# A change to a kernel

A Trainium2 kernel in Tile. Each change is traced through the code before it is run; then its result is given, and at the end why.

## The inputs

From the reference program:

~~~python
kernel_name = 'mk_macaron_d2_jaxref_r8_e0b0c8'
~~~

The reference program's inputs, by name, type and shape:

~~~text
L0_attn_x: float32 [4, 512, 128]
L0_attn_wq: float32 [128, 128]
L0_attn_wk: float32 [128, 128]
L0_attn_wv: float32 [128, 128]
L0_attn_out_w: float32 [128, 128]
L0_attn_out_b: float32 [128]
L0_ffn_q_node_w: float32 [15, 128]
L0_ffn_q_node_b: float32 [15]
L0_ffn_q_w1: float32 [16, 128, 64]
L0_ffn_q_b1: float32 [16, 64]
L0_ffn_q_w2: float32 [16, 64, 128]
L0_ffn_q_b2: float32 [16, 128]
L0_ffn_k_node_w: float32 [15, 128]
L0_ffn_k_node_b: float32 [15]
L0_ffn_k_w1: float32 [16, 128, 64]
L0_ffn_k_b1: float32 [16, 64]
L0_ffn_k_w2: float32 [16, 64, 128]
L0_ffn_k_b2: float32 [16, 128]
L0_ffn_v_node_w: float32 [15, 128]
L0_ffn_v_node_b: float32 [15]
L0_ffn_v_w1: float32 [16, 128, 64]
L0_ffn_v_b1: float32 [16, 64]
L0_ffn_v_w2: float32 [16, 64, 128]
L0_ffn_v_b2: float32 [16, 128]
L1_attn_norm_w: float32 [128]
L1_attn_W_in: float32 [128, 512]
L1_attn_conv_w: float32 [256, 4]
L1_attn_conv_b: float32 [256]
L1_attn_W_x: float32 [256, 96]
L1_attn_W_dt: float32 [64, 256]
L1_attn_b_dt: float32 [256]
L1_attn_A_log: float32 [256, 16]
L1_attn_D: float32 [256]
L1_attn_W_out: float32 [256, 128]
L1_ffn_gate_w: float32 [8, 128]
L1_ffn_gate_bias: float32 [8]
L1_ffn_w1: float32 [8, 256, 128]
L1_ffn_w2: float32 [8, 128, 256]
L1_ffn_w3: float32 [8, 256, 128]
L1_ffn_sw1: float32 [256, 128]
L1_ffn_sw2: float32 [128, 256]
L1_ffn_sw3: float32 [256, 128]
~~~

## The kernel

This version passes the check below.

~~~python
from contextlib import ExitStack
import ml_dtypes
import numpy as np
import concourse.bacc as bacc
import concourse.bass as bass
import concourse.tile as tile
from concourse import mybir
from concourse._compat import with_exitstack
from concourse.bass import ts
from concourse.bass_utils import run_bass_kernel_spmd
F32 = mybir.dt.float32
F32R = mybir.dt.float32r
BF16 = mybir.dt.bfloat16
I32 = mybir.dt.int32
AF = mybir.ActivationFunctionType
ALU = mybir.AluOpType
AX = mybir.AxisListType
P = 128
B, S, D = 4, 512, 128
NT = S // P
EPS = 1e-5
LEAVES, LEAF_W, DEPTH = 16, 64, 4
NODES = LEAVES - 1
NCH = LEAVES * LEAF_W // P
TREES = 3
ALL_LEAVES = TREES * LEAVES
CONST_ROW = TREES * NODES
ONES_ROW = ALL_LEAVES
LEAF_LO = 64
OFF = 2.0**100
K2 = 15
HEADS, HD = 16, 8
HALF = HEADS // 2
FAR = 2.0**100
R_BIAS, R_HH, R_LH, R_HL, R_MAX = 0, 24, 56, 88, 120
EXPERTS, INTER = 8, 256
NST, RANK = 16, 64
DIN = 256
CH = P // NST
@with_exitstack
def macaron(ctx: ExitStack, tc: tile.TileContext, t: dict, stages: int = 6):
    nc = tc.nc
    const = ctx.enter_context(tc.tile_pool(name="const", bufs=1))
    wp = ctx.enter_context(tc.tile_pool(name="work", bufs=1))
    pmm = ctx.enter_context(tc.tile_pool(name="pmm", bufs=6, space=bass.MemoryType.PSUM))
    pac = ctx.enter_context(tc.tile_pool(name="pac", bufs=2, space=bass.MemoryType.PSUM))
    def mm_tile():
        return pmm.tile([P, S], F32, tag="mm", name="mm")
    def ac_tile():
        return pac.tile([P, S], F32, tag="ac", name="ac")
    def tiny(shape, tag, bufs=2, dtype=F32):
        return wp.tile(shape, dtype, tag=tag, name=tag, bufs=bufs)
    def k2(name, dtype=F32):
        return wp.tile([P, S], dtype, tag="k2", name=name, bufs=K2)
    def k4(name, shape=(2, S), dtype=F32):
        return wp.tile([P, *shape], dtype, tag="k4", name=name, bufs=6)
    def k8(name, shape, dtype=F32):
        return wp.tile([P, *shape], dtype, tag="k8", name=name, bufs=5)
    def w4(name, shape=(2, S), dtype=F32R):
        return wp.tile([P, *shape], dtype, tag="w4", name=name, bufs=8)
    def w4s(name, shape=(2, S), dtype=F32R):
        return wp.tile([P, *shape], dtype, tag="w4s", name=name, bufs=4)
    def load(name, engine, dtype=F32):
        src = t[name]
        dst = const.tile(list(src.shape), dtype, tag=f"c_{name}", name=f"c_{name}")
        engine.dma_start(out=dst, in_=src)
        return dst
    def move(out, in_):
        nc.sync.dma_start(out=out.bitcast(F32), in_=in_.bitcast(F32))
    def flat(a):
        return a if len(a.shape) == 2 else a.rearrange("p a b -> p (a b)")
    def split(hi, lo, src, by=None):
        nc.scalar.copy(hi, src)
        (by or nc.gpsimd).tensor_sub(lo, src, hi)
    def load_split(name, src, shape, alloc_hi, alloc_lo, engine, by=None):
        raw = k4("stage", shape)
        engine.dma_start(out=raw, in_=src)
        split(alloc_hi, alloc_lo, raw, by)
    def const_split(name, engine):
        src = t[name]
        hi = const.tile(list(src.shape), F32R, tag=f"h_{name}", name=f"h_{name}")
        lo = const.tile(list(src.shape), F32R, tag=f"l_{name}", name=f"l_{name}")
        load_split(name, src, list(src.shape)[1:], hi, lo, engine)
        return hi, lo
    def mm3(ps, lhs, rhs, start=True, stop=True):
        (lh, ll), (rh, rl) = lhs, rhs
        nc.tensor.matmul(ps, lhsT=lh, rhs=rl, start=start, stop=False)
        nc.tensor.matmul(ps, lhsT=ll, rhs=rh, start=False, stop=False)
        nc.tensor.matmul(ps, lhsT=lh, rhs=rh, start=False, stop=stop)
    x = []
    for b in range(B):
        xb = const.tile([P, NT, D], F32, tag=f"x{b}", name=f"x{b}")
        x.append(xb)
    nc.sync.dma_start(out=x[0], in_=t["x"][0].rearrange("(n p) d -> p n d", p=P))
    ident = load("ident", nc.scalar)
    small = load("small", nc.scalar)
    nodes = const_split("nodes", nc.scalar)
    leafpath = load("leafpath", nc.scalar, BF16)
    path = load("path", nc.scalar, BF16)
    at = {}
    col = 0
    for name, n in SMALL:
        at[name] = small[:, col : col + n]
        col += n
    b1 = tiny([TREES * NCH, P], "b1", 1)
    nc.scalar.dma_start(out=b1, in_=t["fff_b1"])
    for k in range(3):
        part = tiny([TREES * NCH, P], f"b1_{k}", 1, BF16)
        nc.vector.tensor_copy(part, b1)
        nc.scalar.dma_start(out=path[ONES_ROW + k : ONES_ROW + k + 1, :, :], in_=part)
        if k < 2:
            nc.vector.tensor_sub(b1, b1, part)
    fw1, fw2 = [], []
    for k in range(TREES):
        for lst, n, shape in ((fw1, "fff_w1", [NCH * P]), (fw2, "fff_w2", [NCH, D])):
            weight = w4s if k == 2 else w4
            hi, lo = weight(f"{n}_{k}h", shape), weight(f"{n}_{k}l", shape)
            load_split(n, t[f"{n}_{k}"], shape, hi, lo, nc.sync, nc.vector if k == 0 else None)
            lst.append((hi, lo))
        if k == 0:
            for b in range(1, B):
                nc.sync.dma_start(out=x[b], in_=t["x"][b].rearrange("(n p) d -> p n d", p=P))
    raw = k4("stage", [TREES, D])
    nc.sync.dma_start(out=raw, in_=t["fff_b2"])
    fb2 = const.tile([P, TREES, D], F32R, tag="fb2", name="fb2")
    nc.scalar.copy(fb2, raw)
    nc.vector.tensor_sub(fb2[LEAF_LO:], raw[LEAF_LO:], fb2[LEAF_LO:])
    rope = load("rope", nc.gpsimd)
    aw = [const_split(f"attn_w{k}", nc.gpsimd) for k in range(5)]
    out_w = load("out_w", nc.gpsimd)
    out_b = load("out_b", nc.gpsimd)
    later = load("later", nc.gpsimd, BF16)
    later_t = load("later_t", nc.gpsimd, BF16)
    ident_h = load("ident_h", nc.gpsimd, BF16)
    gate_w = const_split("gate_w", nc.gpsimd)
    lower = load("lower", nc.gpsimd)
    w_in = const_split("w_in", nc.gpsimd)
    w_x = load("w_x", nc.gpsimd)
    w_dt = load("w_dt", nc.gpsimd)
    w_out = load("w_out", nc.gpsimd)
    gather = load("gather", nc.gpsimd)
    bc = load("bc", nc.gpsimd)
    spread_r = const.tile([P, CH, P], F32R, tag="spread_r", name="spread_r")
    raw = k4("stage", [CH, P])
    nc.gpsimd.dma_start(out=raw, in_=t["spread"])
    nc.scalar.copy(spread_r, raw)
    def inverse_root(out, in_, eps):
        shape = list(out.shape)
        v, y, s = tiny(shape, "ir_v"), tiny(shape, "ir_y"), tiny(shape, "ir_s")
        nc.vector.tensor_scalar_add(v, in_, eps)
        nc.vector.tensor_scalar(
            y.bitcast(I32), v.bitcast(I32), -0.5, float(0x5F3759DF), ALU.mult, ALU.add
        )
        for k in range(3):
            nc.vector.tensor_mul(s, y, y)
            nc.vector.scalar_tensor_tensor(s, s, -0.5, v, ALU.mult, ALU.mult)
            nc.vector.scalar_tensor_tensor(out if k == 2 else y, s, 1.5, y, ALU.add, ALU.mult)
    def stats(b):
        st = tiny([P, NT, 6], "bn")
        mv = tiny([P, NT, 2], "mv")
        for i in range(NT):
            nc.vector.bn_stats(st[:, i, :], x[b][:, i, :])
        for i in range(NT):
            nc.vector.bn_aggr(mv[:, i, :], st[:, i, :])
        rstd = tiny([P, NT], "rstd")
        inverse_root(rstd, mv[:, :, 1], EPS)
        return mv, rstd
    def layer_norm(b, mv, rstd):
        ln = k2("ln")
        for i in range(NT):
            nc.gpsimd.tensor_scalar(
                ln[:, ts(i, P)], x[b][:, i, :], mv[:, i, 0:1], rstd[:, i : i + 1], ALU.subtract, ALU.mult
            )
        return ln
    def transposed(src):
        ps = mm_tile()
        for i in range(NT):
            nc.tensor.transpose(ps[:, ts(i, P)], src[:, ts(i, P)], ident)
        return ps
    def features(src, scale=None):
        ps = transposed(src)
        hi = wp.tile([P, S], F32R, tag="xh", name="xh", bufs=2)
        lo = wp.tile([P, S], F32R, tag="xl", name="xl", bufs=2)
        if scale is None:
            nc.scalar.copy(hi, ps)
            nc.vector.tensor_sub(lo, ps, hi)
        else:
            nc.scalar.mul(hi, ps, scale)
            nc.vector.scalar_tensor_tensor(lo, ps, scale, hi, ALU.mult, ALU.subtract)
        return hi, lo
    def tree_layer(b):
        mv, rstd = stats(b)
        xn = features(layer_norm(b, mv, rstd))
        ps = mm_tile()
        mm3(ps, nodes, xn)
        bits = wp.tile([P, S], BF16, tag="bits", name="bits", bufs=2)
        nc.vector.tensor_scalar(bits, ps, at["node_b"], 0.0, ALU.add, ALU.is_ge)
        ps = mm_tile()
        nc.tensor.matmul(ps, lhsT=leafpath, rhs=bits, start=True, stop=True)
        miss = wp.tile([P, S], BF16, tag="miss", name="miss", bufs=2)
        nc.vector.tensor_scalar(miss, ps, 0.0, None, ALU.not_equal)
        sel = wp.tile([P, S], F32R, tag="sel", name="sel", bufs=1)
        nc.vector.tensor_scalar(sel, ps, 0.0, None, ALU.is_equal)
        qk = []
        v = None
        for k in range(TREES):
            acc = ac_tile()
            for c in range(NCH):
                ps = mm_tile()
                mm3(ps, [m[:, ts(c, P)] for m in fw1[k]], xn, stop=False)
                nc.tensor.matmul(ps, lhsT=path[:, k * NCH + c, :], rhs=miss, start=False, stop=True)
                h = k2("hh", F32R), k2("hl", F32R)
                nc.scalar.activation(h[0], ps, AF.Relu)
                nc.vector.scalar_tensor_tensor(h[1], ps, 0.0, h[0], ALU.max, ALU.subtract)
                mm3(acc, [m[:, c, :] for m in fw2[k]], h, start=(c == 0), stop=False)
            nc.tensor.matmul(acc, lhsT=fb2[:, k, :], rhs=sel, start=False, stop=True)
            if k < 2:
                hi = k2("qkh", F32R)
                lo = k2("qkl", F32R)
                scale = D**-0.5 if k == 0 else 1.0
                nc.scalar.mul(hi, acc, scale)
                nc.vector.scalar_tensor_tensor(lo, acc, scale, hi, ALU.mult, ALU.subtract)
                qk.append((hi, lo))
            else:
                vf, v = k2("vf"), k2("v")
                nc.scalar.copy(vf, acc)
                nc.vector.tensor_copy(v, transposed(vf))
        out = ac_tile()
        den, nmx = tiny([P, NT], "den"), tiny([P, NT], "nmx")
        for i in range(NT):
            ps = mm_tile()
            mm3(ps, [m[:, ts(i, P)] for m in qk[0]], qk[1])
            nc.vector.tensor_reduce(nmx[:, i : i + 1], ps, AX.X, ALU.max, negate=True)
            p = k2("p")
            nc.scalar.activation(
                p, ps, AF.Exp, bias=nmx[:, i : i + 1], accum_out=den[:, i : i + 1]
            )
            pt = k2("pT")
            (nc.vector.tensor_copy if i % 2 else nc.scalar.copy)(pt, transposed(p))
            for j in range(NT):
                nc.tensor.matmul(
                    out[:, ts(i, P)],
                    lhsT=pt[:, ts(j, P)],
                    rhs=v[:, ts(j, P)],
                    start=(j == 0),
                    stop=(j == NT - 1),
                )
            half = tiny([P, 1], "half")
            nc.vector.reciprocal(half, den[:, i : i + 1])
            nc.vector.tensor_scalar_mul(half, half, 0.5)
            nc.vector.scalar_tensor_tensor(
                x[b][:, i, :], out[:, ts(i, P)], half, x[b][:, i, :], ALU.mult, ALU.add
            )
    def head_consts():
        qs, ks = [], []
        for n, lst, name in ((4, qs, "q_bias"), (2, ks, "k_bias")):
            for u in range(n):
                stack = k4("stack", dtype=F32R)
                nc.gpsimd.memset(stack.bitcast(F32), 1.0)
                for g in range(2):
                    raw = k2("bias")
                    nc.sync.dma_start(out=raw[:R_HH], in_=t[name][u % 2, g])
                    nc.scalar.copy(stack[:R_HH, g, :], raw[:R_HH])
                lst.append(stack)
        vv = k8("vv", (NT, HEADS, 32))
        nc.gpsimd.memset(vv, 0.0)
        nc.gpsimd.memset(vv[:, :, :, HD : HD + 1], 1.0)
        return qs, ks, vv
    def head_layer(b, consts):
        all_qs, ks, vv = consts
        mv, rstd = stats(b)
        xn = features(layer_norm(b, mv, rstd))
        nc.gpsimd.tensor_add(x[b], x[b], out_b.unsqueeze(1).to_broadcast([P, NT, D]))
        parts = []
        for k in range(2):
            r = [k2("rot"), k2("rot")]
            for m in range(2):
                ps = mm_tile()
                mm3(ps, aw[2 * k + m], xn)
                nc.vector.tensor_mul(r[m], ps, rope[:, m, :])
            nc.gpsimd.tensor_add(r[0], r[0], r[1])
            scale = HD**-0.5 if k == 0 else 1.0
            hi, lo = k2("rh", F32R), k2("rl", F32R)
            nc.scalar.mul(hi, r[0], scale)
            nc.vector.scalar_tensor_tensor(lo, r[0], scale, hi, ALU.mult, ALU.subtract)
            parts.append((hi, lo))
        (qh, ql), (kh, kl) = parts
        ps = mm_tile()
        for i in range(NT):
            mm3(ps[:, ts(i, P)], [m[:, ts(i, P)] for m in xn], aw[4])
        nc.scalar.copy(
            vv[:, :, :, :HD], ps.rearrange("p (n h d) -> p n h d", n=NT, h=HEADS)
        )
        o = k2("o")
        for u in range(2):
            qs = all_qs[b % 2 * 2 + u]
            half = slice(u * 64, u * 64 + 64)
            for row, q, k in ((R_HH, qh, kh), (R_LH, ql, kh), (R_HL, qh, kl)):
                move(ks[u][row : row + 32], k[half])
                move(qs[row : row + 32], q[half])
            km = []
            for g in range(2):
                m = k8("km", (4, S), F32R)
                for j in range(4):
                    nc.gpsimd.tensor_scalar(
                        m[:, j, :], ks[u][:, g, :], at["head"][:, j : j + 1], None, ALU.mult
                    )
                km.append(m)
            nmx = tiny([P, NT, HALF], "hmax")
            for g in range(2):
                for i in range(NT):
                    kw = (i + 1) * P
                    each = (4, 2, 1, 1)[i]
                    for j0 in range(0, 4, each):
                        view = mm_tile()[:, : each * kw].rearrange("p (h k) -> p h k", h=each)
                        for n in range(each):
                            nc.tensor.matmul(
                                view[:, n, :],
                                lhsT=qs[:R_MAX, g, ts(i, P)],
                                rhs=km[g][:R_MAX, j0 + n, :kw],
                                start=True,
                                stop=False,
                            )
                            nc.tensor.matmul(
                                view[:, n, i * P :], lhsT=ident_h, rhs=later, start=False, stop=True
                            )
                        out = nmx.rearrange("p n (j g) -> p n j g", g=2)[:, i, j0 : j0 + each, g]
                        nc.vector.tensor_reduce(out, view, AX.X, ALU.max, negate=True)
            ps = ac_tile()
            for i in range(NT):
                nc.tensor.transpose(ps[:HALF, ts(i, P)], nmx[:, i, :], ident)
            mh, ml = k2("mh", F32R), k2("ml", F32R)
            nc.scalar.copy(mh[:HALF], ps[:HALF])
            nc.vector.tensor_sub(ml[:HALF], ps[:HALF], mh[:HALF])
            move(qs[R_MAX : R_MAX + 4], mh[:HALF])
            move(qs[R_MAX + 4 :], ml[:HALF])
            for g in range(2):
                acc = ac_tile()
                for kt in range(NT):
                    n = S - kt * P
                    prob = []
                    each = (1, 1, 2, 4)[kt]
                    for j0 in range(0, 4, each):
                        view = mm_tile()[:, : each * n].rearrange("p (h k) -> p h k", h=each)
                        for j in range(each):
                            nc.tensor.matmul(
                                view[:, j, :],
                                lhsT=km[g][:, j0 + j, ts(kt, P)],
                                rhs=qs[:, g, kt * P :],
                                start=True,
                                stop=False,
                            )
                            nc.tensor.matmul(
                                view[:, j, :P], lhsT=ident_h, rhs=later_t, start=False, stop=True
                            )
                        pt = k2("pt")[:, : each * n].rearrange("p (h k) -> p h k", h=each)
                        nc.scalar.activation(pt, view, AF.Exp)
                        prob += [pt[:, j, :] for j in range(each)]
                    for j in range(4):
                        h = u * HALF + 2 * j + g
                        nc.tensor.matmul(
                            acc[32 * j : 32 * j + 32, kt * P :],
                            lhsT=vv[:, kt, h, :],
                            rhs=prob[j],
                            start=(kt == 0),
                            stop=(kt == NT - 1),
                        )
                mixed = k2("mixed")
                nc.scalar.copy(mixed, acc)
                ps = transposed(mixed).rearrange("p (n j c) -> p n j c", n=NT, j=4)
                rden = tiny([P, NT, 4], "rden")
                nc.vector.reciprocal(rden, ps[:, :, :, HD])
                view = o.rearrange("p (n u j g d) -> p n u j g d", n=NT, u=2, j=4, g=2)
                nc.vector.tensor_mul(
                    view[:, :, u, :, g, :],
                    ps[:, :, :, :HD],
                    rden.unsqueeze(3).to_broadcast([P, NT, 4, HD]),
                )
        oT = k2("oT")
        nc.scalar.copy(oT, transposed(o))
        ps = ac_tile()
        for i in range(NT):
            nc.tensor.matmul(ps[:, ts(i, P)], lhsT=oT[:, ts(i, P)], rhs=out_w, start=True, stop=True)
        nc.vector.tensor_add(flat(x[b]), flat(x[b]), ps)
    def split_experts():
        for e in range(0, EXPERTS + 1, 2):
            n = min(2, EXPERTS + 1 - e)
            hi, lo = k8("moe_h", [2, 2 * INTER], F32R), k8("moe_l", [2, 2 * INTER], F32R)
            load_split(
                "moe", t["moe_w13"][:, e : e + n, :], [n, 2 * INTER], hi[:, :n], lo[:, :n], nc.sync
            )
            for k, part in enumerate((hi, lo)):
                move(t["moe_parts"][:, k, e : e + n, :], part[:, :n])
    def expert_seconds():
        w2 = []
        for k in range(3):
            n = 2 if k == 2 else 8
            w = tiny([P, n, D], "moe_w2", 1) if k == 2 else k8("moe_w2", [n, D])
            nc.sync.dma_start(out=w, in_=t["moe_w2"][:, 8 * k : 8 * k + n, :])
            w2 += [w[:, c, :] for c in range(n)]
        return w2
    def expert_firsts(e):
        n = min(2, EXPERTS + 1 - e)
        parts = []
        for k in range(2):
            w = w4s("moe_w13", (2, 2 * INTER))
            move(w[:, :n], t["moe_parts"][:, k, e : e + n, :])
            parts.append(w)
        return [[w[:, k, :] for w in parts] for k in range(n)]
    def expert_layer(b, w2, last):
        mv, rstd = stats(b)
        xn = features(layer_norm(b, mv, rstd))
        E = EXPERTS
        ps = ac_tile()
        mm3(ps[:E], gate_w, xn)
        lgT = k2("lgT")
        nc.scalar.copy(lgT[:E], ps[:E])
        ps = ac_tile()
        for i in range(NT):
            nc.tensor.transpose(ps[:, ts(i, E)], lgT[:E, ts(i, P)], ident[:E, :E])
        lg = ps[:, : NT * E].rearrange("p (n e) -> p n e", e=E)
        def g(name, shape):
            return tiny([P, *shape], f"g_{name}", 1)
        top, tot = g("top", [NT]), g("tot", [NT])
        ex, sc, bi, rank = (g(n, [NT, E]) for n in ("ex", "sc", "bi", "rank"))
        comb = tiny([P, NT, E], "comb")
        gt, eq = g("gt", [NT, E, E]), g("eq", [NT, E, E])
        def over(a):
            return a.unsqueeze(2).to_broadcast([P, NT, E])
        nc.vector.tensor_reduce(top, lg, AX.X, ALU.max)
        nc.vector.tensor_sub(ex, lg, over(top))
        nc.scalar.activation(ex, ex, AF.Exp)
        nc.vector.tensor_reduce(tot, ex, AX.X, ALU.add)
        nc.vector.reciprocal(tot, tot)
        nc.vector.tensor_mul(sc, ex, over(tot))
        nc.vector.tensor_add(bi, sc, at["gate_b"].unsqueeze(1).to_broadcast([P, NT, E]))
        other = bi.unsqueeze(2).to_broadcast([P, NT, E, E])
        own = bi.unsqueeze(3).to_broadcast([P, NT, E, E])
        nc.vector.tensor_tensor(gt, other, own, ALU.is_gt)
        nc.vector.tensor_tensor(eq, other, own, ALU.is_equal)
        nc.vector.tensor_mul(eq, eq, lower.unsqueeze(1).to_broadcast([P, NT, E, E]))
        nc.vector.tensor_add(gt, gt, eq)
        nc.vector.tensor_reduce(rank, gt, AX.X, ALU.add)
        nc.vector.tensor_scalar(rank, rank, 1.5, 0.25, ALU.is_lt, ALU.mult)
        nc.vector.tensor_mul(comb, rank, sc)
        w13 = []
        for e in range(E + 1):
            if e % 2 == 0:
                w13 += expert_firsts(e)
            h = []
            for c in range(2):
                ps1, ps3 = mm_tile(), mm_tile()
                mm3(ps1, [m[:, ts(c, P)] for m in w13[e]], xn)
                mm3(ps3, [m[:, ts(2 + c, P)] for m in w13[e]], xn)
                u = k2("u")
                nc.scalar.activation(u, ps1, AF.Tanh, scale=0.5)
                nc.vector.scalar_tensor_tensor(u, u, 1.0, ps1, ALU.add, ALU.mult)
                nc.vector.tensor_mul(u, u, ps3)
                h.append(u)
            acc = ac_tile()
            for i in range(NT):
                for c in range(2):
                    nc.tensor.matmul(
                        acc[:, ts(i, P)],
                        lhsT=h[c][:, ts(i, P)],
                        rhs=w2[e * 2 + c],
                        start=(c == 0),
                        stop=(c == 1),
                    )
            if e < E:
                y = k2("y")
                nc.vector.tensor_mul(
                    y.rearrange("p (n d) -> p n d", n=NT),
                    acc.rearrange("p (n d) -> p n d", n=NT),
                    comb[:, :, e : e + 1].to_broadcast([P, NT, D]),
                )
                nc.gpsimd.tensor_add(flat(x[b]), flat(x[b]), y)
            else:
                nc.vector.scalar_tensor_tensor(
                    flat(x[b]), acc, 0.25, flat(x[b]), ALU.mult, ALU.add
                )
        if last:
            store(b)
    def state_consts():
        A = const.tile([P, 2 * NST], F32, tag="A", name="A")
        nc.scalar.activation(A, at["A_log"], AF.Exp)
        nc.vector.tensor_scalar_mul(A, A, -1.0)
        taps = const.tile([P, 10], F32, tag="taps", name="taps")
        nc.vector.tensor_scalar_mul(taps, at["conv"], 0.5)
        nc.vector.tensor_scalar_mul(w_out, w_out, 0.5)
        return A, taps
    def state_layer(b, consts):
        A, taps = consts
        mv, rstd = stats(b)
        rms = tiny([P, NT], "rms")
        nc.vector.tensor_mul(rms, rstd, rstd)
        nc.vector.tensor_mul(rms, rms, mv[:, :, 1])
        inverse_root(rms, rms, EPS)
        ln = layer_norm(b, mv, rstd)
        nc.gpsimd.tensor_add(flat(x[b]), flat(x[b]), ln)
        hid = k2("hid")
        for i in range(NT):
            nc.gpsimd.tensor_scalar(
                hid[:, ts(i, P)], ln[:, ts(i, P)], rms[:, i : i + 1], None, ALU.mult
            )
        xn = features(hid, at["norm_w"])
        xs, sz, conv = (w4(n, dtype=F32) for n in ("xs", "sz", "conv"))
        for c in range(2):
            ps = mm_tile()
            mm3(ps, [m[:, ts(c, P)] for m in w_in], xn)
            tap = taps[:, c * 4 : c * 4 + 4]
            cv = conv[:, c, :]
            nc.vector.tensor_scalar(cv, ps, tap[:, 3:4], taps[:, 8 + c : 9 + c], ALU.mult, ALU.add)
            for k in range(1, 4):
                nc.vector.scalar_tensor_tensor(
                    cv[:, k:], ps[:, : S - k], tap[:, 3 - k : 4 - k], cv[:, k:], ALU.mult, ALU.add
                )
        nc.scalar.activation(xs, conv, AF.Tanh)
        nc.vector.scalar_tensor_tensor(xs, xs, 1.0, conv, ALU.add, ALU.mult)
        for c in range(2):
            ps = mm_tile()
            mm3(ps, [m[:, ts(2 + c, P)] for m in w_in], xn)
            nc.scalar.activation(sz[:, c, :], ps, AF.Tanh, scale=0.5)
            nc.vector.scalar_tensor_tensor(sz[:, c, :], sz[:, c, :], 1.0, ps, ALU.add, ALU.mult)
        ps = mm_tile()
        for c in range(2):
            nc.tensor.matmul(ps, lhsT=w_x[:, c, :], rhs=xs[:, c, :], start=(c == 0), stop=(c == 1))
        xd = k2("xd")
        nc.scalar.copy(xd, ps)
        bcs = w4("bcs", dtype=F32)
        for k in range(2):
            ps = mm_tile()
            nc.tensor.matmul(ps, lhsT=bc[:, k, :], rhs=xd, start=True, stop=True)
            nc.scalar.copy(bcs[:, k, :], ps)
        e, u, pos, dt = (w4(n, dtype=F32) for n in ("e", "u", "pos", "dt"))
        for c in range(2):
            ps = mm_tile()
            nc.tensor.matmul(ps, lhsT=w_dt[:, ts(c, P)], rhs=xd, start=True, stop=True)
            b_dt = at["b_dt"][:, c : c + 1]
            nc.scalar.activation(e[:, c, :], ps, AF.Abs, bias=b_dt)
            nc.vector.tensor_scalar(pos[:, c, :], ps, b_dt, 0.0, ALU.add, ALU.max)
        nc.scalar.activation(e, e, AF.Exp, scale=-1.0)
        nc.vector.tensor_scalar_add(u, e, 1.0)
        nc.scalar.activation(dt, u, AF.Ln)
        nc.vector.scalar_tensor_tensor(u, u, 1.0, e, ALU.subtract, ALU.subtract)
        nc.gpsimd.tensor_sub(pos, pos, u)
        nc.vector.tensor_add(dt, dt, pos)
        dtx = e
        nc.gpsimd.tensor_mul(dtx, dt, xs)
        stacks = []
        for c in range(2):
            stack = k8("stack", (2, 2, S), F32R)
            for m, src in enumerate((dt, dtx)):
                lo = k2("lo", dtype=F32R)
                for k, half in enumerate((slice(0, 64), slice(64, P))):
                    nc.scalar.copy(stack[half, m, k, :], src[half, c, :])
                    nc.gpsimd.tensor_sub(lo[half], src[half, c, :], stack[half, m, k, :])
                move(stack[64:, m, 0, :], lo[:64])
                move(stack[:64, m, 1, :], lo[64:])
            stacks.append(stack)
        ps_y = []
        for c in range(2):
            acc = ac_tile()
            for a in range(4):
                hcs = []
                for g in range(4):
                    tl = 4 * g + a
                    k = c * NST + tl
                    ps = [mm_tile(), mm_tile()]
                    for m in range(2):
                        nc.tensor.matmul(
                            ps[m],
                            lhsT=spread_r[:, tl % CH, :],
                            rhs=stacks[c][:, m, tl // CH, :],
                            start=True,
                            stop=True,
                        )
                    dA, dBx, hs = k2("dA"), k2("dBx"), k2("hs")
                    nc.scalar.activation(dA, ps[0], AF.Exp, scale=A[:, k : k + 1])
                    nc.vector.tensor_mul(dBx, ps[1], bcs[:, 0, :])
                    nc.vector.tensor_tensor_scan(hs, dA, dBx, 0.0, ALU.mult, ALU.add)
                    nc.gpsimd.tensor_mul(hs, hs, bcs[:, 1, :])
                    hcs.append(hs)
                for g in range(4):
                    nc.tensor.matmul(
                        acc[32 * g : 32 * g + 32, :],
                        lhsT=gather[:, a, :],
                        rhs=hcs[g],
                        start=(a == 0),
                        stop=(a == 3),
                    )
            ps_y.append(acc)
            nc.vector.scalar_tensor_tensor(
                xs[:, c, :], xs[:, c, :], at["D"][:, c : c + 1], acc, ALU.mult, ALU.add
            )
            nc.gpsimd.tensor_mul(xs[:, c, :], xs[:, c, :], sz[:, c, :])
        ps = ac_tile()
        for i in range(NT):
            for c in range(2):
                nc.tensor.matmul(
                    ps[:, ts(i, P)],
                    lhsT=xs[:, c, ts(i, P)],
                    rhs=w_out[:, c, :],
                    start=(c == 0),
                    stop=(c == 1),
                )
        nc.vector.tensor_add(flat(x[b]), flat(x[b]), ps)
    def store(b):
        nc.sync.dma_start(out=t["out"][b].rearrange("(n p) d -> p n d", p=P), in_=x[b])
    def each(f, *args):
        for b in range(B):
            f(b, *args)
    w2 = None
    for layer in range(stages):
        if layer in (0, 2):
            each(tree_layer)
        elif layer == 1:
            split_experts()
            each(head_layer, head_consts())
        elif layer == 3:
            w2 = expert_seconds()
            each(expert_layer, w2, False)
        elif layer == 4:
            each(state_layer, state_consts())
        else:
            each(expert_layer, w2, True)
    if stages < 6:
        each(store)
SMALL = [
    ("node_b", 1),
    ("gate_b", EXPERTS),
    ("norm_w", 1),
    ("head", 4),
    ("conv", 10),
    ("b_dt", 2),
    ("A_log", 2 * NST),
    ("D", 2),
]
def _head_rows():
    rows = []
    for u in range(2):
        for j in range(4):
            for d in range(HD):
                for g in range(2):
                    rows.append((u * HALF + 2 * j + g) * HD + d)
    return np.array(rows)
def _rounded(v):
    m, e = np.frexp(np.asarray(v, np.float64))
    return np.ldexp(np.rint(m * 4096) / 4096, e)
def _constants():
    f = np.float32
    path = np.zeros((P, TREES * NCH, P), f)
    leafpath = np.zeros((P, P), f)
    leafpath[CONST_ROW, ALL_LEAVES:LEAF_LO] = 1.0
    leafpath[CONST_ROW, LEAF_LO + ALL_LEAVES :] = 1.0
    for k in range(TREES):
        for leaf in range(LEAVES):
            node = 0
            n, cols = k * NCH + leaf // 2, slice(leaf % 2 * LEAF_W, (leaf % 2 + 1) * LEAF_W)
            path[k * LEAVES + leaf, n, cols] = -OFF
            for d in range(DEPTH):
                right = leaf >> (DEPTH - 1 - d) & 1
                for base in (0, LEAF_LO):
                    leafpath[k * NODES + node, base + k * LEAVES + leaf] += -1.0 if right else 1.0
                    leafpath[CONST_ROW, base + k * LEAVES + leaf] += right
                node = 2 * node + 1 + right
    rows = _head_rows()
    half = D // 2
    freqs = f(1.0) / f(10000.0) ** (np.arange(half, dtype=f) / f(half))
    ang = freqs[:, None] * np.arange(S, dtype=f)[None, :]
    sin, cos = np.sin(ang), np.cos(ang)
    rope = np.stack([np.concatenate([cos, cos]), np.concatenate([-sin, sin])], axis=1)[rows]
    pos = np.arange(S, dtype=np.float64)
    q_bias = np.zeros((2, 2, R_HH, S), np.float64)
    k_bias = np.zeros((2, 2, R_HH, S), np.float64)
    for c in range(6):
        k_bias[:, :, 4 * c : 4 * c + 4] = pos if c in (0, 3) else 1.0
    for h in range(HEADS):
        u, j, g = h // HALF, h % HALF // 2, h % 2
        slope = np.float64(f(2.0 ** (-8.0 * (h + 1) / HEADS)))
        up = _rounded(slope)
        for c, part in ((0, up), (3, slope - up)):
            q_bias[u, g, 4 * c + j] = part
            lost = -part * pos
            q_bias[u, g, 4 * (c + 1) + j] = _rounded(lost)
            q_bias[u, g, 4 * (c + 2) + j] = lost - _rounded(lost)
    row = np.arange(P)
    of_row = np.where((row < R_HH) | (row >= R_MAX), row % 4, (row - R_HH) % 32 // HD)
    head = (of_row[:, None] == np.arange(4)).astype(f)
    k_after_q = np.triu(np.full((P, P), -FAR, f), 1)
    lower = np.tril(np.ones((EXPERTS, EXPERTS), f), -1)
    spread = np.zeros((P, CH, P), f)
    gather = np.zeros((P, 4, 32), f)
    bc = np.zeros((P, 2, P), f)
    for p in range(P):
        for tl in range(CH):
            for base in (0, 64):
                spread[base + tl * CH + p // NST, tl, p] = 1.0
        for a in range(4):
            gather[p, a, a * CH + p // NST] = 1.0
        for k in range(2):
            bc[RANK + k * NST + p % NST, k, p] = 1.0
    return {
        "ident": np.eye(P, dtype=f),
        "ident_h": np.eye(P, dtype=ml_dtypes.bfloat16),
        "path": path.astype(ml_dtypes.bfloat16),
        "leafpath": leafpath.astype(ml_dtypes.bfloat16),
        "rope": rope.astype(f),
        "q_bias": q_bias.astype(f),
        "k_bias": k_bias.astype(f),
        "later": k_after_q.astype(ml_dtypes.bfloat16),
        "later_t": k_after_q.T.astype(ml_dtypes.bfloat16),
        "lower": np.broadcast_to(lower, (P, EXPERTS, EXPERTS)),
        "spread": spread,
        "gather": gather,
        "bc": bc,
    }, head
def _arrays(a):
    f = np.float32
    def padded(m, rows, cols):
        out = np.zeros((rows, cols), f)
        out[: m.shape[0], : m.shape[1]] = m
        return out
    def by_chunk(v):
        return v.reshape(-1, P, *v.shape[1:]).swapaxes(0, 1)
    arrays, head = _constants()
    arrays["x"] = a["L0_attn_x"]
    fff = {n: [a[f"L0_ffn_{k}_{n}"] for k in "qkv"] for n in ("node_w", "node_b", "w1", "b1", "w2", "b2")}
    arrays["nodes"] = padded(np.concatenate(fff["node_w"]).T, P, P)
    fb2 = np.zeros((P, TREES, D), f)
    for k in range(TREES):
        arrays[f"fff_w1_{k}"] = fff["w1"][k].transpose(1, 0, 2).reshape(D, LEAVES * LEAF_W)
        arrays[f"fff_w2_{k}"] = by_chunk(fff["w2"][k].reshape(LEAVES * LEAF_W, D))
        for base in (0, LEAF_LO):
            fb2[base + k * LEAVES : base + (k + 1) * LEAVES, k] = fff["b2"][k]
    arrays["fff_b2"] = fb2
    arrays["fff_b1"] = np.concatenate([v.reshape(-1, P) for v in fff["b1"]])
    rows = _head_rows()
    for k, n in enumerate(("wq", "wk")):
        w = a[f"L0_attn_{n}"]
        arrays[f"attn_w{2 * k}"] = w[rows].T
        arrays[f"attn_w{2 * k + 1}"] = w[(rows + D // 2) % D].T
    arrays["attn_w4"] = a["L0_attn_wv"].T
    arrays["out_w"] = a["L0_attn_out_w"].T
    arrays["out_b"] = np.broadcast_to(a["L0_attn_out_b"], (P, D))
    arrays["gate_w"] = a["L1_ffn_gate_w"].T
    w13 = [np.concatenate([a[f"L1_ffn_w{n}"], a[f"L1_ffn_sw{n}"][None]]) for n in "13"]
    arrays["moe_w13"] = np.concatenate(w13, axis=1).transpose(2, 0, 1)
    w2 = np.concatenate([a["L1_ffn_w2"], a["L1_ffn_sw2"][None]])
    arrays["moe_w2"] = by_chunk(w2.transpose(0, 2, 1).reshape(-1, D))
    arrays["w_in"] = a["L1_attn_W_in"]
    arrays["w_x"] = by_chunk(padded(a["L1_attn_W_x"], DIN, P))
    arrays["w_dt"] = padded(a["L1_attn_W_dt"], P, DIN)
    arrays["w_out"] = by_chunk(a["L1_attn_W_out"])
    parts = {
        "node_b": padded(np.concatenate(fff["node_b"])[:, None], P, 1),
        "gate_b": np.broadcast_to(a["L1_ffn_gate_bias"], (P, EXPERTS)),
        "norm_w": a["L1_attn_norm_w"][:, None],
        "head": head,
        "conv": np.concatenate(
            [by_chunk(a["L1_attn_conv_w"]).reshape(P, -1), by_chunk(a["L1_attn_conv_b"])], axis=1
        ),
        "b_dt": by_chunk(a["L1_attn_b_dt"]),
        "A_log": by_chunk(a["L1_attn_A_log"].reshape(-1)),
        "D": by_chunk(a["L1_attn_D"]),
    }
    assert all(parts[n].shape == (P, k) for n, k in SMALL)
    arrays["small"] = np.concatenate([parts[n] for n, _ in SMALL], axis=1)
    return {n: np.ascontiguousarray(v) for n, v in arrays.items()}
def build(arrays, stages=6):
    nc = bacc.Bacc("TRN2", target_bir_lowering=False, num_devices=1)
    t = {
        n: nc.dram_tensor(f"in_{n}", v.shape, mybir.dt.from_np(v.dtype), kind="ExternalInput").ap()
        for n, v in arrays.items()
    }
    t["moe_parts"] = nc.dram_tensor("moe_parts", (P, 2, EXPERTS + 1, 2 * INTER), F32R).ap()
    t["out"] = nc.dram_tensor("out", (B, S, D), F32, kind="ExternalOutput").ap()
    with tile.TileContext(nc) as tc:
        macaron(tc, t, stages)
    return nc
def kernel(**inputs):
    arrays = _arrays({n: np.asarray(v) for n, v in inputs.items()})
    nc = build(arrays)
    r = run_bass_kernel_spmd(nc, [{f"in_{n}": v for n, v in arrays.items()}], core_ids=[0])
    return r.results[0]["out"]
~~~

## The check

Each version is built for the chip and then run in the instruction-level simulator with its race detector on. The run must end, and the outputs must be finite and agree with the reference within bounds. A version can fail by a data race, a semaphore race, a deadlock, NaN or inf, wrong values, a read of memory that it has not written, or a refusal by the build. The simulator fills memory that was never written with NaN and refuses most reads of bytes that still belong to an earlier tile. Tile gives a tile its slot at its first write; tiles of one tag take their slots in the order in which the code first writes them, while other ready work may be reordered; a deadlock over slots is found when the kernel is built.

## Change 1, to the kernel above

~~~diff
--- before.py
+++ after.py
@@ -162,14 +162,15 @@
             nc.vector.bn_stats(st[:, i, :], x[b][:, i, :])
         for i in range(NT):
             nc.vector.bn_aggr(mv[:, i, :], st[:, i, :])
-        rstd = tiny([P, NT], "rstd")
+        rstd, shift = tiny([P, NT], "rstd"), tiny([P, NT], "shift")
         inverse_root(rstd, mv[:, :, 1], EPS)
-        return mv, rstd
-    def layer_norm(b, mv, rstd):
+        nc.vector.scalar_tensor_tensor(shift, mv[:, :, 0], -1.0, rstd, ALU.mult, ALU.mult)
+        return mv[:, :, 1], rstd, shift
+    def layer_norm(b, rstd, shift):
         ln = k2("ln")
         for i in range(NT):
             nc.gpsimd.tensor_scalar(
-                ln[:, ts(i, P)], x[b][:, i, :], mv[:, i, 0:1], rstd[:, i : i + 1], ALU.subtract, ALU.mult
+                ln[:, ts(i, P)], x[b][:, i, :], rstd[:, i : i + 1], shift[:, i : i + 1], ALU.mult, ALU.add
             )
         return ln
     def transposed(src):
@@ -189,8 +190,8 @@
             nc.vector.scalar_tensor_tensor(lo, ps, scale, hi, ALU.mult, ALU.subtract)
         return hi, lo
     def tree_layer(b):
-        mv, rstd = stats(b)
-        xn = features(layer_norm(b, mv, rstd))
+        var, rstd, shift = stats(b)
+        xn = features(layer_norm(b, rstd, shift))
         ps = mm_tile()
         mm3(ps, nodes, xn)
         bits = wp.tile([P, S], BF16, tag="bits", name="bits", bufs=2)
@@ -268,8 +269,8 @@
         return qs, ks, vv
     def head_layer(b, consts):
         all_qs, ks, vv = consts
-        mv, rstd = stats(b)
-        xn = features(layer_norm(b, mv, rstd))
+        var, rstd, shift = stats(b)
+        xn = features(layer_norm(b, rstd, shift))
         nc.gpsimd.tensor_add(x[b], x[b], out_b.unsqueeze(1).to_broadcast([P, NT, D]))
         parts = []
         for k in range(2):
@@ -303,7 +304,7 @@
                 m = k8("km", (4, S), F32R)
                 for j in range(4):
                     nc.gpsimd.tensor_scalar(
-                        m[:, j, :], ks[u][:, g, :], at["head"][:, j : j + 1], None, ALU.mult
+                        m[:, j, :], ks[u][:, g, :], at["head"][:, j : j + 1], 0.0, ALU.mult, ALU.add
                     )
                 km.append(m)
             nmx = tiny([P, NT, HALF], "hmax")
@@ -348,13 +349,19 @@
                                 lhsT=km[g][:, j0 + j, ts(kt, P)],
                                 rhs=qs[:, g, kt * P :],
                                 start=True,
-                                stop=False,
-                            )
-                            nc.tensor.matmul(
-                                view[:, j, :P], lhsT=ident_h, rhs=later_t, start=False, stop=True
+                                stop=True,
                             )
                         pt = k2("pt")[:, : each * n].rearrange("p (h k) -> p h k", h=each)
                         nc.scalar.activation(pt, view, AF.Exp)
+                        nc.gpsimd.affine_select(
+                            out=pt[:, :, :P],
+                            in_=pt[:, :, :P],
+                            pattern=[[0, each], [1, P]],
+                            compare_op=ALU.is_ge,
+                            fill=0.0,
+                            base=0,
+                            channel_multiplier=-1,
+                        )
                         prob += [pt[:, j, :] for j in range(each)]
                     for j in range(4):
                         h = u * HALF + 2 * j + g
@@ -408,8 +415,8 @@
             parts.append(w)
         return [[w[:, k, :] for w in parts] for k in range(n)]
     def expert_layer(b, w2, last):
-        mv, rstd = stats(b)
-        xn = features(layer_norm(b, mv, rstd))
+        var, rstd, shift = stats(b)
+        xn = features(layer_norm(b, rstd, shift))
         E = EXPERTS
         ps = ac_tile()
         mm3(ps[:E], gate_w, xn)
@@ -491,17 +498,17 @@
         return A, taps
     def state_layer(b, consts):
         A, taps = consts
-        mv, rstd = stats(b)
+        var, rstd, shift = stats(b)
         rms = tiny([P, NT], "rms")
         nc.vector.tensor_mul(rms, rstd, rstd)
-        nc.vector.tensor_mul(rms, rms, mv[:, :, 1])
+        nc.vector.tensor_mul(rms, rms, var)
         inverse_root(rms, rms, EPS)
-        ln = layer_norm(b, mv, rstd)
+        ln = layer_norm(b, rstd, shift)
         nc.gpsimd.tensor_add(flat(x[b]), flat(x[b]), ln)
         hid = k2("hid")
         for i in range(NT):
             nc.gpsimd.tensor_scalar(
-                hid[:, ts(i, P)], ln[:, ts(i, P)], rms[:, i : i + 1], None, ALU.mult
+                hid[:, ts(i, P)], ln[:, ts(i, P)], rms[:, i : i + 1], 0.0, ALU.mult, ALU.add
             )
         xn = features(hid, at["norm_w"])
         xs, sz, conv = (w4(n, dtype=F32) for n in ("xs", "sz", "conv"))
~~~

### Trace

**Step 1. Hunks in order.**
- `stats`: adds a [P, NT] tile `shift` (tag "shift", bufs 2). It returns `mv[:, :, 1]`, `rstd`, `shift`.
- `layer_norm`: the gpsimd `tensor_scalar` becomes x * rstd + shift.
- `tree_layer`, `head_layer`, `expert_layer`: new unpacking only.
- `head_layer`, `km`: the head mask product gains `0.0, ALU.add`.
- `head_layer`, second score pass: the matmul adding `later_t` is gone, and the first matmul takes `stop=True`. A gpsimd `affine_select` on `pt[:, :, :P]` follows the Exp. Tag k2 and the PSUM tag mm are touched.
- `state_layer`: `mv[:, :, 1]` becomes `var`, and the `hid` product gains `0.0, ALU.add`.

**Step 2. Is `shift` right and written in time?** The line is `scalar_tensor_tensor(shift, mv[:, :, 0], -1.0, rstd, ALU.mult, ALU.mult)`, that is (mean * -1) * rstd. Then x * rstd - mean * rstd equals (x - mean) * rstd. It stands after `inverse_root(rstd, ...)`, whose k == 2 trip writes `rstd`. Shapes are [128, 4] against [128, 4], with a stride of 2 on the mean. Rounding differs by about one fp32 ulp of the mean term, which is small for a residual stream of moderate mean. Value and order hold.

**Step 3. Slots of the small tiles.** "shift" costs 2 * 16 data bytes per partition; even with padding to 128 B it is a few hundred bytes. The growth is small. In `state_layer`, `var` is a view of the current `mv` tile. The next "mv" allocation comes with the next `stats`, and a tile is released only after all its accessors, so the view is still live at `tensor_mul(rms, rms, var)`. No cycle arises.

**Step 4. Two-op gpsimd forms.** The operands of `layer_norm` are [P, 1] fp32 scalars, both in SBUF and both of one dtype. In `km`, scalar one is a [P, 1] pointer and scalar two an immediate 0.0, and the output is F32R in SBUF. Adding 0.0 leaves every value except that -0.0 may turn to +0.0. No PSUM operand appears. `ks` rows are all written: `memset(stack.bitcast(F32), 1.0)` covers 128 rows, and the copies and moves cover rows 0 to 119. Both forms close.

**Step 5. Accumulation flags after the removed matmul.** For kt = 0, `each` = 1 and n = 512, so one full-bank group starts and stops. For kt = 2, `each` = 2 and n = 256: j = 0 writes columns 0..255 and j = 1 writes 256..511, each with `start=True, stop=True`. The second start clears written-bits over the bank but not data, and nothing accumulates into j = 0 later. For kt = 3, four groups of 128 behave likewise. The Exp reads data only.

**Step 6. Is the select's geometry causal?** In this pass lhsT is `km[g][:, j0 + j, ts(kt, P)]`, so the output partition is key p. The free index f is a query starting at kt * 128. The removed `later_t` is the transpose of `np.triu(-FAR, 1)`, with entries at row > column, so it masked p > f. The select computes 0 + 0 * h + 1 * f - p and keeps where this is >= 0. For p = 0 all are kept; for p = 64 columns 64..127 are kept; for p = 127 only column 127. For kt = 3 with `each` = 4 the pattern [[0, 4], [1, 128]] matches the view [128, 4, 128]. For kt = 0 it is [[0, 1], [1, 128]] over a view [128, 1, 512] cut to 128 columns. The geometry is equal.

**Step 7. Engine and order of the select.** `pt` comes from tag k2 in SBUF, so gpsimd may touch it. Its input and output are the same elements. The Exp writes before it and the matmuls with `rhs=prob[j]` read after it; Tile tracks both through the tile accesses. The k2 ring has 15 slots. At kt = 0 four `pt` tiles are live beside, for u = 0, two rh/rl pairs and `o`; the number of live tiles does not change from the old code, so no new slot wait appears.

**Step 8. What values does Exp now see above the diagonal?** Before, the argument there held -2^100 and Exp gave 0. Now the argument is raw score + bias - row maximum. The maximum comes from the first pass, which still adds `later`, so it covers permitted keys only and does not bound future keys. Can the bias grow large?

`q_bias` holds `part` against `k_bias` = pos, plus `-part * pos` against 1.0, so the bias is slope * (k - q). For a future key it is positive. Slope of head h is 2^(-8(h+1)/16). For h = 0 (u = 0, j = 0, g = 0) this is 0.70711. Within the diagonal block the largest k - q is 127, giving 89.80; 126 gives 89.10; 125 gives 88.39. Head 1 has slope 0.5, giving 63.5.

**Step 9. Does that overflow fp32?** The largest finite fp32 corresponds to exp(88.72). For query 0 of the sequence, the only permitted key is key 0, so the subtracted maximum is s(0,0) with bias 0. At key 127 the argument is 89.80 + s(0,127) - s(0,0). It overflows unless s(0,127) is at least 1.08 below s(0,0). Query 0 with key 126 and query 1 with key 127 sit at 89.10. There are 4 batches and 4 diagonal blocks. Small score differences overflow at once by the bias alone; large ones overflow for some pairs by their spread. For blocks kt >= 1 the maximum may include earlier keys, but their bias is negative. Thus `nc.scalar.activation(pt, view, AF.Exp)` writes +inf into `pt` for some element, practically whatever the input draw.

**Step 10. Does the select remove it?** The inf positions have p > f and lie inside `[:, :, :P]`, so a true selection puts 0.0 there before the P·V matmul. The final output would then be finite. If the select multiplied by a mask, inf * 0 would be NaN; the Trainium skill does not say how it works. The inf is nonetheless produced by the Exp and read by gpsimd, and the check's failures include NaN or inf without limiting them to the returned array.

**Step 11. Remaining places.** `later_t` is still loaded and unread, which is harmless. `state_layer` keeps its algebra: rstd² * var, then `inverse_root`.

**Step 12. Weighing.** Normalisation, flags, geometry, ordering and slots hold. The one fault is step 9: head 0's unmasked diagonal block reaches an argument near 89.8, over 88.72, so Exp yields inf before the select clears it. The forecast is an inf met on the way, in the first head layer. The doubt is whether an intermediate inf that is later replaced is counted; if it is not, the version should pass.

Verdict before the run: it produces NaN or inf (chance of passing: 30 in 100).

### Result

The version produced NaN or inf.

~~~text
NonfiniteError: dt.float32@mm_2352_set:[[512, 128], [1, 512]]_acted has 6 nonfinite elements, 0.0091552734375%
~~~

## Trying a fix

Step 9 found this fault. `mm_2352` with `_acted` fits its PSUM `view` after `AF.Exp`; the 6 nonfinite elements are 0.00916% of 128 x 512. The Exp argument needs a bound between permitted scores, near 0 or less, and 88.72, before the select runs.

~~~diff
--- before.py
+++ after.py
@@ -353,5 +353,6 @@
                             )
                         pt = k2("pt")[:, : each * n].rearrange("p (h k) -> p h k", h=each)
-                        nc.scalar.activation(pt, view, AF.Exp)
+                        nc.vector.tensor_scalar(pt, view, 60.0, None, ALU.min)
+                        nc.scalar.activation(pt, pt, AF.Exp)
                         nc.gpsimd.affine_select(
                             out=pt[:, :, :P],
~~~

Exp now receives at most 60, so it gives at most about 1.1e26, finite; `affine_select` then writes 0.0 over every future key. Permitted scores sit near or below 0 and pass the clamp unchanged. The same `pt` serves as intermediate, so the k2 count does not grow. The build already succeeded with the other hunks. What remains open is a hidden fault in the select or in the two-op normalisation, which the run had not fully reached. Chance of passing: 87 in 100.

The patched version passed the check.

The run confirms that bounding the Exp's argument at 60 ends the failure, and that the select and the two-op forms pass with it; it was not run on a chip. The patch cures the fault: permitted scores, near 0 or less, pass unchanged. It gives up Exp reading PSUM directly, and clamps the whole `view`, where `[:, :, :P]` would do. No run tested any other hunk alone.

## Why change 1 failed

A mask applied after an Exp cannot protect the Exp itself: every argument, masked positions included, has to stay below about 88.72 in fp32. Before the change the matmul with `rhs=later_t` added -2^100 at the future keys ahead of the Exp, so their size did not matter. That an intermediate inf fails the check rests on the message.

On a chip the Exp would likely saturate to inf too. `affine_select` with `fill=0.0` might then clear every such element, but that was not run, so harm to the output is unclear.

The trace in hindsight. The forecast was right, by the right cause. Steps 8 and 9 decided it, and their arithmetic holds.

Step 9's "practically whatever the input draw" rested on a guess about score sizes; the one draw that was run agrees with it but cannot show it for every draw. Step 10 left open whether an inf later replaced is counted; the message settles that it is, at the activation. How the select treats inf remains not run, since the patched version hands it finite values. Step 5's account of separate starts in one bank stands, and the patched version passed with those flags.

To carry over. When a causal mask moves from before an Exp to after it, see that the Exp's argument stays below about 88.72 at the masked positions too. Count the position bias there, and do not rely on a maximum taken over permitted keys only, since it does not bound the masked ones.
